# A change to a kernel

A Trainium2 kernel in raw Bass. Each change is traced through the code before it is run; then its result is given, and at the end why.

## The inputs

From the reference program:

~~~python
kernel_name = 'mk_adaln_d2_jaxref_r8_5e7a4c'
~~~

The reference program's inputs, by name, type and shape:

~~~text
L0_attn_x: float32 [8, 512, 128]
L0_attn_Wq: float32 [128, 1024]
L0_attn_Wk: float32 [128, 256]
L0_attn_Wv: float32 [128, 256]
L0_attn_Wo: float32 [1024, 128]
L0_ffn_w_gate: float32 [352, 128]
L0_ffn_w_up: float32 [352, 128]
L0_ffn_w_down: float32 [128, 352]
L0_c: float32 [8, 128]
L0_wmod: float32 [128, 768]
L1_attn_Wq: float32 [128, 128]
L1_attn_bq: float32 [128]
L1_attn_Wk: float32 [128, 128]
L1_attn_bk: float32 [128]
L1_attn_Wv: float32 [128, 128]
L1_attn_bv: float32 [128]
L1_attn_Wo: float32 [128, 128]
L1_attn_bo: float32 [128]
L1_attn_rel_bias_table: float32 [32, 16]
L1_attn_grep_W: float32 [8, 8]
L1_attn_grep_b: float32 [8]
L1_attn_grep_a: float32 [1, 16, 1, 1]
L1_ffn_w_gate: float32 [352, 128]
L1_ffn_w_up: float32 [352, 128]
L1_ffn_w_down: float32 [128, 352]
L1_c: float32 [8, 128]
L1_wmod: float32 [128, 768]
~~~

## The kernel

This version passes the check below. Parts that the changes do not touch are left out, as marked.

~~~python
from contextlib import ExitStack
import numpy as np
import concourse.bass as bass
from concourse import mybir
F32 = mybir.dt.float32
BF16 = mybir.dt.bfloat16
FP16 = mybir.dt.float16
I32 = mybir.dt.int32
ALU = mybir.AluOpType
ACT = mybir.ActivationFunctionType
X = mybir.AxisListType.X
B, L, D = 8, 512, 128
QT = L // 128
TILES = B * QT
H0, KV0, DH0 = 16, 4, 64
G0 = H0 // KV0
# ... lines 17 to 22 stand in the diff
            return ex.enter_context(nc.sbuf_tensor(f"{tag}_{name}", shape, dt))
        def psb(name, shape, dt=F32):
            return ex.enter_context(nc.psum_tensor(f"{tag}_{name}", shape, dt))
        def sem(name):
            return ex.enter_context(nc.semaphore(f"{tag}_{name}"))
        c_sb = tsb("c", [B, D])
# ... lines 29 to 37 left out
        loaded, exped, silu_ok, tr_ok, ct_ok = sem("loaded"), sem("exped"), sem("silu"), sem("tr"), sem("ct")
        mt_ok, bc_ok, bc_used, chain = sem("mt"), sem("bc"), sem("bcu"), sem("chain")
        block = ex.enter_context(nc.Block())
        @block.sync
        def _(sp):
            sp.dma_start(c_sb[:], c).then_inc(loaded, 16)
            sp.dma_start(w[:], wmod).then_inc(loaded, 16)
        @block.scalar
        def _(act):
            act.wait_ge(loaded, 32)
            nc.scalar.activation(e_sb[:], c_sb[:], ACT.Exp, scale=-1.0).then_inc(exped, 1)
            for b in range(B):
                act.wait_ge(bc_ok, b + 1)
                nc.scalar.activation(out_bc[:, b, :, :], pM[:, b % 2, :].rearrange("p (a d) -> p a d", d=D),
                                     ACT.Copy).then_inc(bc_used, 1)
# ... lines 53 to 67 left out
        def _(dve):
# ... lines 69 to 76 left out
            nc.vector.tensor_tensor(s_sb[:], c_sb[:], e_sb[:], ALU.mult).then_inc(silu_ok, 1)
            dve.wait_ge(tr_ok, 1)
            nc.vector.tensor_copy(cT[:], pT[:, 0:B]).then_inc(ct_ok, 1)
            nc.vector.tensor_copy(cB[:], pT[:, 0:B].unsqueeze(2).to_broadcast([D, B, 128])).then_inc(ct_ok, 1)
# ... lines 81 to 85 left out
            for g in (0, 3):
                link(nc.vector.tensor_scalar(sgn[:], out_bc[:, :, g, :], 0.0, 2.0, ALU.is_ge, ALU.mult))
# ... lines 88 to 90 left out
                link(nc.vector.scalar_tensor_tensor(out=out_bc[:, :, g, :], in0=sgn[:], scalar=-1.0,
                                                    in1=mag[:], op0=ALU.add, op1=ALU.mult))
FIRST, LAST = -7, 66
LOOP_FROM, PERIOD, ROUNDS = 3, 16, 3
def pipeline():
    steps = {}
    for s in range(FIRST, LAST + 1):
        def pair(p):
            return 0 <= p < B * PAIRS
        def seq(off):
            b, r = divmod(s - off, 8)
            return b if r == 0 and 0 <= b < B else None
        slots = [[] for _ in range(8)]
        if pair(s):
            for kt in range(QT):
# ... lines 106 to 113 stand in the diff
            slots[3].append(("RS", s + 3))
# ... lines 115 to 121 stand in the diff
        if pair(s - 1):
            for n, k in enumerate((2, 3, 4, 5, 6, 6, 7, 7)):
                slots[k].append(("D", s - 1, n // 4, n % 4))
        if pair(s):
            for n, k in enumerate((1, 1, 3, 3, 5, 5, 7, 7)):
                slots[k].append(("L", s, n // 2, n % 2))
        if (b := seq(-7)) is not None:
            slots[5].append(("LN", b, 0))
            slots[6].append(("LN", b, 1))
# ... lines 131 to 136 stand in the diff
                slots[3 + m].append(("K", b, m, 1))
                slots[5 + m].append(("KS", b, m))
                slots[6 + m].append(("KH", b, m))
                slots[7].append(("KL", b, m))
        if (b := seq(-4)) is not None:
            slots[5].append(("V", b, 0))
            slots[6].append(("V", b, 1))
        steps[s] = [it for sl in slots for it in sl]
    return steps
def layer0_attention(nc, x_sb, modT, mod_bc, ident, dram):
    steps = pipeline()
    job, rope = {}, {}
    for s in range(FIRST, LAST + 1):
        for it in steps[s]:
            if it[0] in ("A", "K", "B", "M", "O", "V", "HT", "W"):
# ... lines 152 to 157 stand in the diff
    with ExitStack() as ex:
        def sb(name, shape, dt=F32):
            return ex.enter_context(nc.sbuf_tensor(f"a0_{name}", shape, dt))
        def psb(name, shape, dt=F32):
# ... lines 162 to 170 stand in the diff
        ident16 = sb("ident16", [128, 128], FP16)
        half = sb("half", [128, QT])
        eps = sb("eps", [128, QT])
        stats = sb("stats", [128, QT, 6])
        mv = sb("mv", [128, QT, 2])
# ... lines 176 to 190 stand in the diff
        nmx = sb("nmx", [128, 2, 8])
# ... lines 192 to 197 stand in the diff
        oT = sb("oT", [128, PAIRS, L])
        yg = sb("yg", [128, QT, D])
        ps_s = psb("ps_s", [128, 2, 2, L])
# ... lines 201 to 213 stand in the diff
        o_done, o_rec, on_done, oT_done, wo_done, yg_done, x_done = (
            sem(n) for n in ("od", "orec", "ond", "otd", "wod", "ygd", "xd"))
        block = ex.enter_context(nc.Block())
        LO_ENGINE = ["pool"] * 6 + ["dve"] * 2
        N_DVE = LO_ENGINE.count("dve")
        N_POOL = 8 - N_DVE
        class Turn:
            def __init__(self, eng, i):
                self.eng, self.i = eng, i
            def wait(self, s, value, per_turn):
                if self.i is not None:
                    self.eng.wait_ge(s, self.i * per_turn + value)
                elif value > 0:
                    self.eng.wait_ge(s, value)
            def pairs(self, s, count, per_pair):
                self.wait(s, count * per_pair, PERIOD * per_pair)
            def seqs(self, s, count, per_seq):
                self.wait(s, count * per_seq, 2 * per_seq)
            def jobs(self, s2, n, more):
                self.wait(s2[n % 2], n // 2 + more, JOBS16 // 2)
            def earlier(self, n, m):
                if n % 2 != m % 2:
# ... lines 236 to 243 stand in the diff
            for s in range(FIRST, LOOP_FROM):
                for it in steps[s]:
                    item(Turn(eng, None), it)
            with eng.Fori(0, ROUNDS) as i:
                t = Turn(eng, i)
                for s in range(LOOP_FROM, LOOP_FROM + PERIOD):
                    for it in steps[s]:
                        item(t, it)
            for s in range(LOOP_FROM + PERIOD * ROUNDS, LAST + 1):
                for it in steps[s]:
                    item(Turn(eng, None), it)
        def x_tile(t, b, qt):
            if t.i is None:
                return x_sb[:, QT * b + qt, :]
            return x_sb[:, bass.ds(t.i * (2 * QT) + (QT * b + qt), 1), :].rearrange("p a d -> p (a d)")
        def x_seq(t, b):
            if t.i is None:
                return x_sb[:, QT * b:QT * (b + 1), :]
# ... lines 262 to 268 stand in the diff
            def item(t, it):
                kind = it[0]
                if kind == "RL":
                    p, r, sl = it[1], rope[it[1:]], it[1] % 4
# ... lines 273 to 300 stand in the diff
                n = job.get(it)
                bank = ps_m[:, n % 2, :] if n is not None else None
                if n is not None:
                    t.jobs(free, n, 0)
                if kind == "HT":
                    b = it[1]
                    t.seqs(ln_done, b + 1, QT)
                    for qt in range(QT):
                        last = nc.tensor.transpose(bank[:, qt * 128:(qt + 1) * 128], xhat[:, qt, :], ident[:])
# ... lines 310 to 340 stand in the diff
                    last = nc.tensor.transpose(bank[0:8, 0:64].bitcast(FP16), nmx16[:, p % 2, :], ident16[:])
                elif kind == "C":
                    p, kt = it[1:]
# ... lines 344 to 353 stand in the diff
                    last.then_inc(s_done, 1)
                elif kind == "D":
                    p, h, qt = it[1:]
                    b, j = divmod(p, PAIRS)
                    g = 2 * j // G0
                    if h == 0 and qt == 0:
                        t.pairs(lo_pool, p + 1, N_POOL)
                        t.pairs(lo_dve, p + 1, N_DVE)
                        t.jobs(free, job[("V", b, 1)], 1)
                    if qt == 0:
                        t.wait(on_done, 2 * (p - 1) + h + 1, 2 * PERIOD)
                    out = ps_o[:, h, qt * 65:qt * 65 + 65]
                    for kt in range(QT):
                        hi = probs[:, p % 2, kt, h, :].bitcast(BF16)[:, qt * 256 + 1:(qt + 1) * 256:2]
                        lo = p_lo[:, p % 2, kt, h, qt * 128:(qt + 1) * 128]
                        nc.tensor.matmul(out, hi, v_hi[:, b % 2, kt, g, 0:65], start=(kt == 0), stop=False)
                        nc.tensor.matmul(out[:, 0:DH0], hi, v_lo[:, b % 2, kt, g, :], start=False, stop=False)
                        last = nc.tensor.matmul(out, lo, v_hi[:, b % 2, kt, g, 0:65], start=False, stop=(kt == QT - 1))
                    if qt == QT - 1:
                        last.then_inc(o_done, 1)
                elif kind == "O":
                    p = it[1]
                    t.pairs(on_done, p + 1, 2)
                    for qt in range(QT):
                        last = nc.tensor.transpose(bank[:, qt * 128:(qt + 1) * 128], o_n[:, p % 2, qt, :], ident[:])
                elif kind == "W":
                    b = it[1]
                    t.earlier(n, job[("O", PAIRS * b + PAIRS - 1)])
                    for qt in range(QT):
                        for j in range(PAIRS):
                            last = nc.tensor.matmul(bank[:, qt * D:(qt + 1) * D], oT[:, j, qt * 128:(qt + 1) * 128],
                                                    wo[:, j, :], start=(j == 0), stop=(j == PAIRS - 1))
                if n is not None:
                    last.then_inc(full[n % 2], 1)
            run(pe, item)
        @block.scalar
# ... lines 390 to 395 stand in the diff
                if kind in ("HT", "V", "M", "O"):
                    bank = ps_m[:, n % 2, :]
                    t.jobs(full, n, 1)
                if kind == "HT":
# ... lines 400 to 412 stand in the diff
                    if kt == 0:
                        t.pairs(o_done, p - 1, 2)
                    nc.scalar.activation(probs[:, p % 2, kt, :, :], ps_s[:, kt % 2, :, :], ACT.Exp,
                                         scale=DH0 ** -0.5).then_inc(exp_done, 1)
# ... lines 417 to 424 stand in the diff
                    nc.scalar.activation(nmT[:, p % 2, :], bank[0:8, 0:64].bitcast(FP16),
                                         ACT.Copy).then_inc(free[n % 2], 1)
                elif kind == "O":
                    p = it[1]
                    b, j = divmod(p, PAIRS)
                    nc.scalar.activation(oT[:, j, :], bank, ACT.Copy).then_inc(free[n % 2], 1)
            run(act, item)
        @block.vector
        def _(dve):
# ... lines 434 to 441 stand in the diff
            last.then_inc(swapped, 1)
            def item(t, it):
                kind = it[0]
                n = job.get(it)
                if kind == "LN" and it[2] == 0:
                    b = it[1]
                    for qt in range(QT):
                        last = nc.vector.bn_stats(stats[:, qt, :], x_tile(t, b, qt))
                    nc.vector.drain()
                    for qt in range(QT):
                        last = nc.vector.bn_aggr(mv[:, qt, :], stats[:, qt, :])
                    last.then_inc(ln_agg, 1)
                elif kind == "LN" and it[2] == 2:
                    b = it[1]
                    t.seqs(ln_rstd, b + 1, 1)
                    if b >= 1:
                        t.jobs(full, job[("HT", b - 1)], 1)
                    for qt in range(QT):
                        nc.vector.tensor_scalar(xhat[:, qt, :], x_tile(t, b, qt), mv[:, qt, 0:1], rstd[:, qt:qt + 1],
                                                ALU.subtract, ALU.mult).then_inc(ln_done, 1)
                elif kind in ("A", "K"):
                    swap = it[-1]
                    r = rope[it[1:-1]]
                    t.jobs(full, n, 1)
                    if swap == 0:
                        t.ropes(rope_sum, r - 1, 1)
                    nc.vector.tensor_tensor((rs if swap else rc)[:, r % 2, :], ps_m[:, n % 2, :],
                                            (sin if swap else cos)[:], ALU.mult).then_inc(free[n % 2], 1)
# ... lines 470 to 490 stand in the diff
                    pr = probs[:, p % 2, kt, h, :]
                    nc.vector.tensor_tensor(p_lo[:, p % 2, kt, h, :], pr, pr.bitcast(BF16)[:, 1:2 * L:2],
                                            ALU.subtract).then_inc(lo_dve, 1)
                elif kind == "D" and it[3] == QT - 1:
                    p, h, _ = it[1:]
                    t.wait(o_done, 2 * p + h + 1, 2 * PERIOD)
                    out = ps_o[:, h, 0:QT * 65].rearrange("p (a c) -> p a c", c=65)
                    nc.vector.reciprocal(rsum[:, h, :], out[:, :, DH0]).then_inc(o_rec, 1)
                    t.wait(o_rec, 2 * p + h + 1, 2 * PERIOD)
                    nc.vector.tensor_tensor(o_n[:, p % 2, :, h * DH0:(h + 1) * DH0], out[:, :, 0:DH0],
                                            rsum[:, h, :].unsqueeze(2).to_broadcast([128, QT, DH0]),
                                            ALU.mult).then_inc(on_done, 1)
                elif kind == "W":
                    b = it[1]
                    t.jobs(full, n, 1)
                    bi = t.seq_index(b)
                    ga = mod_bc[:, b:b + 1, 0, :] if t.i is None else mod_bc[:, bass.ds(bi, 1), 0, :]
                    nc.vector.tensor_tensor(yg[:], ps_m[:, n % 2, :].rearrange("p (a d) -> p a d", d=D),
                                            ga.to_broadcast([128, QT, D]), ALU.mult).then_inc(free[n % 2], 1)
            run(dve, item)
        @block.gpsimd
# ... lines 512 to 518 stand in the diff
                    b = it[1]
                    t.seqs(ln_agg, b + 1, 1)
                    nc.gpsimd.tensor_tensor(veps[:], mv[:, :, 1], eps[:], ALU.add).then_inc(ln_eps, 1)
                    t.seqs(ln_eps, b + 1, 1)
                    nc.gpsimd.tensor_tensor(rstd[:], veps[:], half[:], ALU.pow).then_inc(ln_rstd, 1)
                elif kind in ("RS", "KS"):
                    key = it[1:]
                    r = rope[key]
                    t.jobs(free, job[("A" if kind == "RS" else "K",) + key + (1,)], 1)
                    t.ropes(rope_lo, r - 1, 1)
                    nc.gpsimd.tensor_tensor(rot[:, r % 2, :], rc[:, r % 2, :], rs[:, r % 2, :],
                                            ALU.add).then_inc(rope_sum, 1)
# ... lines 531 to 538 stand in the diff
                    pr = probs[:, p % 2, kt, h, :]
                    nc.gpsimd.tensor_tensor(p_lo[:, p % 2, kt, h, :], pr, pr.bitcast(BF16)[:, 1:2 * L:2],
                                            ALU.subtract).then_inc(lo_pool, 1)
                elif kind == "W":
                    b = it[1]
                    t.jobs(free, job[it], 1)
# ... lines 545 to 548 left out
KB, NB = D // BLK, INNER // BLK
# ... lines 550 to 556 left out
def fp4_scales(eng, x, amax, scale, rinv):
    eng.tensor_reduce(amax, x, axis=X, op=ALU.max, apply_absolute_value=True)
    eng.drain()
    eng.tensor_scalar(scale, amax, 1.0 / 6.0, TINY, ALU.mult, ALU.max)
    eng.drain()
    eng.reciprocal(amax, scale)
    eng.drain()
    eng.tensor_scalar(rinv, amax, TIE_DOWN, None, ALU.mult)
    eng.drain()
def ffn_weights(nc, ex, ident, dram, tag, w_gu, w_dn):
    with ExitStack() as e2:
# ... lines 568 to 577 left out
        def _(sp):
            sp.wait_ge(zeroed, 1)
            for a, name in ((0, "w_gate"), (1, "w_up")):
                sp.dma_start(wf[:, 3 * a * D:(3 * a + 2) * D].rearrange("p (t k) -> p t k", k=D),
                             dram[name][0:256, :].rearrange("(t p) k -> p t k", p=128)).then_inc(loaded, 16)
                sp.dma_start(wf[0:96, (3 * a + 2) * D:(3 * a + 3) * D],
                             dram[name][256:INNER, :]).then_inc(loaded, 16)
            sp.dma_start(wf[:, 6 * D:], dram["w_down"]).then_inc(loaded, 16)
        @block.vector
        def _(dve):
# ... lines 588 to 591 left out
            nc.vector.tensor_tensor(wr[:], w[:], sc[:, 2, :].unsqueeze(2).to_broadcast([128, n, BLK]), ALU.mult)
            nc.vector.drain()
            nc.vector.tensor_scalar(wm[:].bitcast(I32), wr[:].bitcast(I32), EXPONENT, None, ALU.bitwise_and)
            nc.vector.drain()
            nc.vector.tensor_scalar(wm[:], wm[:], MAGIC, MAGIC, ALU.mult, ALU.max)
            nc.vector.drain()
            nc.vector.tensor_tensor(wr[:], wr[:], wm[:], ALU.add)
            nc.vector.drain()
            nc.vector.tensor_tensor(wr[:], wr[:], wm[:], ALU.subtract)
            nc.vector.drain()
            nc.vector.tensor_tensor(w[:], wr[:], sc[:, 1, :].unsqueeze(2).to_broadcast([128, n, BLK]),
                                    ALU.mult).then_inc(quantized, 1)
        @block.tensor
        def _(pe):
            pe.wait_ge(quantized, 1)
            for a in range(2):
                for k, (k0, rows) in enumerate(K_TILES):
                    src = wf[0:rows, (3 * a + k) * D:(3 * a + k + 1) * D]
# ... lines 610 to 621 left out
def ffn(nc, x_sb, mod_bc, ident, dram, tag):
    with ExitStack() as ex:
        def sb(name, shape, dt=F32):
            return ex.enter_context(nc.sbuf_tensor(f"{tag}_{name}", shape, dt))
        def psb(name, shape):
            return ex.enter_context(nc.psum_tensor(f"{tag}_{name}", shape, F32))
        def sem(name):
            return ex.enter_context(nc.semaphore(f"{tag}_{name}"))
# ... lines 630 to 648 left out
        s2 = sb("s2", [128, 3, QT * NB])
# ... lines 650 to 658 left out
        (agg, rstd_ok, xhat_ok, r1_ok, c1_ok, n1_ok, q1_ok, hT_full, hT_read, gu_full, sig_ok, gu_read,
         r2_ok, c2_ok, n2_ok, q2_ok, t_full, t_read, y_full, y_read) = (
            sem(n) for n in ("agg rstd xhat r1 c1 n1 q1 htf htr guf sig gur "
# ... lines 662 to 667 left out
        def _(pe):
# ... lines 669 to 678 left out
            def turn(g, half):
# ... lines 680 to 682 left out
                for t in range(2):
                    n0 = (2 * half + t) * INNER
                    for k, (k0, rows) in enumerate(K_TILES):
                        dst = ps_t[0:rows, k // 2, (k % 2) * 256 + t * 128:(k % 2) * 256 + (t + 1) * 128]
# ... lines 687 to 716 left out
        def _(act):
# ... lines 718 to 720 left out
            for i in STEPS:
                if has(i):
                    sigmoid(i, 1)
                if has(i + 1):
                    act.wait_ge(r1_ok, i + 2)
                    nc.scalar.activation(c1[:], r1[:], ACT.Square, scale=CURVE).then_inc(c1_ok, 1)
                if has(i - 1):
                    for half in range(2):
# ... lines 729 to 733 left out
                        nc.scalar.activation(h2T[0:96, 2, :], ps_t[0:96, 1, 0:256], ACT.Copy).then_inc(t_read, 1)
                if has(i + 1):
                    act.wait_ge(hT_full, i + 2)
                    nc.scalar.activation(hqT[:], ps_h[:], ACT.Copy).then_inc(hT_read, 1)
                if has(i):
                    act.wait_ge(r2_ok, i + 1)
                    nc.scalar.activation(c2[:], r2[:], ACT.Square, scale=CURVE).then_inc(c2_ok, 1)
                if has(i + 1):
                    sigmoid(i + 1, 0)
                if has(i + 2):
                    act.wait_ge(rstd_ok, i + 3)
                    x = x_sb[:, QT * (i + 2):QT * (i + 3), :]
                    for t in range(QT):
                        nc.scalar.activation(xhat[:, t, :], x[:, t, :], ACT.Identity, bias=shift[:, t:t + 1],
                                             scale=rstd[:, t:t + 1]).then_inc(xhat_ok, 1)
        @block.vector
        def _(dve):
            def hidden(g, half):
                dve.wait_ge(sig_ok, 2 * g + half + 1)
                part = h2[:, 2 * half:2 * half + 2, :]
                nc.vector.tensor_tensor(part, sig[:], ps_gu[:, :, 0, 0:INNER], ALU.mult)
                nc.vector.drain()
                nc.vector.tensor_tensor(part, part, ps_gu[:, :, 1, 0:INNER], ALU.mult).then_inc(gu_read, 1)
            def scaled(x, r, s, n):
                nc.vector.tensor_reduce(s[:, 0, :], x, axis=X, op=ALU.max, apply_absolute_value=True)
                nc.vector.drain()
                nc.vector.tensor_scalar(s[:, 1, :], s[:, 0, :], -1.0 / 6.0, -TINY, ALU.mult, ALU.min)
                nc.vector.drain()
                nc.vector.reciprocal(s[:, 0, :], s[:, 1, :])
                nc.vector.drain()
                nc.vector.tensor_scalar(s[:, 2, :], s[:, 0, :], -TIE_DOWN, None, ALU.mult)
                nc.vector.drain()
                return nc.vector.tensor_tensor(r[:], x, s[:, 2, :].unsqueeze(2).to_broadcast([128, n, BLK]), ALU.mult)
            def negated_round(r, c):
# ... lines 768 to 770 left out
                nc.vector.drain()
                return nc.vector.scalar_tensor_tensor(out=rf, in0=cf, scalar=LIFT, in1=rf, op0=ALU.add,
                                                      op1=ALU.subtract)
            for i in STEPS:
                if has(i):
                    hidden(i, 0)
                if has(i + 1):
# ... lines 778 to 780 left out
                    nc.vector.drain()
                    nc.vector.tensor_tensor(h[:], h[:], mod_bc[:, g:g + 1, 1, :].to_broadcast([128, QT, D]), ALU.add)
                    nc.vector.drain()
# ... lines 784 to 791 left out
                if has(i):
                    nc.vector.drain()
                    if i >= 1:
                        dve.wait_ge(q2_ok, i)
                    scaled(h2[:].rearrange("p t (n k) -> p (t n) k", k=BLK), r2, s2, QT * NB).then_inc(r2_ok, 1)
                if has(i + 2):
# ... lines 798 to 800 left out
                    nc.vector.drain()
# ... lines 802 to 804 left out
                if has(i - 1):
# ... lines 806 to 808 left out
                    nc.vector.tensor_tensor(yg[:], ps_y[:], mod_bc[:, g:g + 1, 3, :].to_broadcast([128, QT, D]),
                                            ALU.mult).then_inc(y_read, 1)
                    nc.vector.drain()
# ... lines 812 to 816 left out
        def _(pool):
# ... lines 818 to 820 left out
            nc.gpsimd.drain()
            for i in STEPS:
                if has(i - 1):
# ... lines 824 to 827 left out
                    nc.gpsimd.tensor_tensor(q2[:], r2[:], s2[:, 1, :].unsqueeze(2).to_broadcast([128, QT * NB, BLK]),
                                            ALU.mult).then_inc(q2_ok, 1)
                if has(i + 1):
# ... lines 831 to 834 left out
                    nc.gpsimd.tensor_tensor(q1[:], r1[:], s1[:, 1, :].unsqueeze(2).to_broadcast([128, QT * KB, BLK]),
                                            ALU.mult).then_inc(q1_ok, 1)
                if has(i + 2):
# ... lines 838 to 841 left out
                    nc.gpsimd.drain()
# ... lines 843 to 845 left out
                    nc.gpsimd.drain()
                    nc.gpsimd.tensor_tensor(shift[:], negm[:], rstd[:], ALU.mult).then_inc(rstd_ok, 1)
# ... lines 848 to 851 left out
def layer1_attention(nc, x_sb, modT, mod_bc, ident, dram):
    tag = "a1"
    with ExitStack() as ex:
        def sb(name, shape, dt=F32):
            return ex.enter_context(nc.sbuf_tensor(f"{tag}_{name}", shape, dt))
        def sem(name):
            return ex.enter_context(nc.semaphore(f"{tag}_{name}"))
# ... lines 859 to 863 left out
        bias = sb("bias", [128, B, B, H1])
        grep_a = sb("grep_a", [128, H1])
        with ExitStack() as e2:
# ... lines 867 to 884 left out
            def _(sp):
# ... lines 886 to 896 left out
                for dst, src in loads:
                    sp.dma_start(dst, src).then_inc(loaded, 16)
            @block.vector
            def _(dve):
# ... lines 901 to 904 left out
                nc.vector.drain()
# ... lines 906 to 935 left out
        hT = sb("hT", [D, B, 128])
# ... lines 937 to 953 left out
        (agg, rstd_ok, xhat_ok, h_full, h_read, q_full, q_read, eg_ok, s_mul_pool, s_mul_dve, s_sum, score_ok, prob_ok,
         p_mul_pool, p_mul_dve, p_sum, on_ok, o_full, o_read, y_full, qkv_used) = (
            sem(n) for n in "agg rstd xhat hf hr qf qr eg smp smd ss sc pr pmp pmd ps on of or yf qu".split())
# ... lines 957 to 973 left out
        def _(pe):
            with pe.Fori(0, QT) as i:
                def after(s, n, per):
                    pe.wait_ge(s, i * per + n)
# ... lines 978 to 1004 left out
        def _(act):
            with act.Fori(0, QT) as i:
                def after(s, n, per):
                    act.wait_ge(s, i * per + n)
                after(h_full, 1, 1)
                for b in range(B):
                    nc.scalar.activation(hT[:, b, :], ps_h[:, b, :], ACT.Identity, bias=modT[:, 0, b:b + 1],
                                         scale=modT[:, 1, b:b + 1]).then_inc(h_read, 1)
                for b in range(B):
                    after(q_full, b + 1, B)
                    nc.scalar.activation(qkvg[:, b, :], ps_q[:, b % 2, 0:NW], ACT.Copy).then_inc(q_read, 1)
                after(q_read, B, B)
                nc.scalar.activation(eg[:].rearrange("p b c h -> p b (c h)"), qkvg[:, :, 3 * D:NW], ACT.Exp,
                                     scale=-1.0).then_inc(eg_ok, 1)
# ... lines 1019 to 1021 left out
                nc.scalar.activation(oT[:], ps_y[:], ACT.Copy).then_inc(o_read, 1)
        @block.gpsimd
        def _(pool):
            nc.gpsimd.memset(consts[:, 0, :], -0.5)
            nc.gpsimd.memset(consts[:, 1, :], LN_EPS)
            nc.gpsimd.drain()
            with pool.Fori(0, QT) as i:
                def after(s, n, per):
                    pool.wait_ge(s, i * per + n)
                after(agg, 1, 1)
                nc.gpsimd.tensor_tensor(veps[:], mv[:, :, 1], consts[:, 1, :], ALU.add)
                nc.gpsimd.drain()
# ... lines 1034 to 1045 left out
        def _(dve):
            with dve.Fori(0, QT) as i:
                def after(s, n, per):
                    dve.wait_ge(s, i * per + n)
# ... lines 1050 to 1052 left out
                nc.vector.drain()
# ... lines 1054 to 1063 left out
                nc.vector.drain()
                nc.vector.reciprocal(eg[:], eg[:])
                nc.vector.drain()
                nc.vector.tensor_tensor(gate[:], eg[:, :, 1, :], grep_a[:].unsqueeze(1).to_broadcast([128, B, H1]),
                                        ALU.mult)
                nc.vector.drain()
                nc.vector.scalar_tensor_tensor(out=gate[:], in0=gate[:], scalar=-1.0, in1=eg[:, :, 0, :],
                                               op0=ALU.add, op1=ALU.mult)
                nc.vector.drain()
                nc.vector.tensor_scalar(gate[:], gate[:], 2.0, None, ALU.add)
                nc.vector.drain()
# ... lines 1075 to 1092 left out
                nc.vector.drain()
                nc.vector.tensor_reduce(mx[:], score[:].rearrange("p t s h -> p t h s"), axis=X, op=ALU.max)
                nc.vector.drain()
                nc.vector.tensor_tensor(score[:], score[:], mx[:].unsqueeze(2).to_broadcast([128, B, B, H1]),
                                        ALU.subtract).then_inc(score_ok, 1)
# ... lines 1098 to 1104 left out
                nc.vector.drain()
                after(p_sum, B, B)
                nc.vector.tensor_tensor(o_n[:].rearrange("p t (h d) -> p t h d", d=DH1),
                                        ps_o[:].rearrange("p t (h d) -> p t h d", d=DH1),
                                        den[:].unsqueeze(3).to_broadcast([128, B, H1, DH1]), ALU.mult).then_inc(on_ok, 1)
                after(y_full, 1, 1)
                nc.vector.tensor_tensor(yg[:], ps_y[:], mod_bc[:, :, 0, :], ALU.mult)
                nc.vector.drain()
                nc.vector.tensor_tensor(x, x, yg[:], ALU.add)
                nc.vector.drain()
def program(nc, t, out):
    with ExitStack() as ex:
        def sb(name, shape, dt=F32):
            return ex.enter_context(nc.sbuf_tensor(name, shape, dt))
# ... lines 1119 to 1122 left out
        with ExitStack() as e2:
# ... lines 1124 to 1126 left out
            def _(sp):
                sp.dma_start(ident[:], t["ident"]).then_inc(x_in, 16)
                sp.dma_start(x_sb[:], t["x"].rearrange("b (t p) d -> p (b t) d", p=128)).then_inc(x_in, 16)
                sp.wait_ge(x_in, 32)
        modulation(nc, ex, sb, t["c0"], t["wmod0"], modT, mod_bc, ident, "m0")
        layer0_attention(nc, x_sb, modT, mod_bc, ident, dict(
            wq=t["wq0"], wk=t["wk0"], wv=t["wv0"], wo=t["wo0"], cos=t["cos"], sin=t["sin"]))
        ffn(nc, x_sb, mod_bc, ident, dict(w_gate=t["wg0"], w_up=t["wu0"], w_down=t["wd0"]), "f0")
        modulation(nc, ex, sb, t["c1"], t["wmod1"], modT, mod_bc, ident, "m1")
        layer1_attention(nc, x_sb, modT, mod_bc, ident, dict(
            wq=t["wq1"], wk=t["wk1"], wv=t["wv1"], wo=t["wo1"], bq=t["bq1"], bk=t["bk1"], bv=t["bv1"], bo=t["bo1"],
            table=t["table"], gw=t["gw"], gb=t["gb"], ga=t["ga"], mask=t["mask"]))
        ffn(nc, x_sb, mod_bc, ident, dict(w_gate=t["wg1"], w_up=t["wu1"], w_down=t["wd1"]), "f1")
        with ExitStack() as e2:
# ... lines 1141 to 1143 left out
            def _(sp):
                sp.dma_start(out.rearrange("b (t p) d -> p (b t) d", p=128), x_sb[:]).then_inc(stored, 16)
                sp.wait_ge(stored, 16)
# ... lines 1147 to 1150 left out
    "bq1": "L1_attn_bq", "bk1": "L1_attn_bk", "bv1": "L1_attn_bv", "bo1": "L1_attn_bo",
    "table": "L1_attn_rel_bias_table", "gw": "L1_attn_grep_W", "gb": "L1_attn_grep_b", "ga": "L1_attn_grep_a",
    "wg1": "L1_ffn_w_gate", "wu1": "L1_ffn_w_up", "wd1": "L1_ffn_w_down", "c1": "L1_c", "wmod1": "L1_wmod",
}
def tables():
# ... lines 1156 to 1163 stand in the diff
            "mask": np.repeat(np.eye(H1, dtype=np.float32), DH1, axis=0)}
def kernel(**inputs):
    import concourse.bacc as bacc
    from concourse.bass_utils import run_bass_kernel_spmd
    nc = bacc.Bacc("TRN2", target_bir_lowering=False, num_devices=1)
    arrays = {k: np.ascontiguousarray(inputs[v]) for k, v in NAMES.items()}
    arrays["gw"] = np.ascontiguousarray(np.tile(arrays["gw"].T, (H1, 1)))
# ... lines 1171 to 1173 left out
    out = nc.dram_tensor("out_x", (B, L, D), F32, kind="ExternalOutput").ap()
# ... lines 1175 to 1177 left out
~~~

## The check

Each version is built for the chip and then run in the instruction-level simulator with its race detector on. The run must end, and the outputs must be finite and agree with the reference within bounds. A version can fail by a data race, a semaphore race, a deadlock, NaN or inf, wrong values, a read of memory that it has not written, or a refusal by the build. The simulator fills memory that was never written with NaN and refuses most reads of bytes that still belong to an earlier tile.

## Change 1, to the kernel above

~~~diff
--- before.py
+++ after.py
@@ -17,6 +17,8 @@
 PAIRS = H0 // 2
 LN_EPS = 1e-5
 SHIFT = 1024.0
+WSCALE = 1024.0
+NR = 4
 def modulation(nc, ctx, sb, c, wmod, out_t, out_bc, ident, tag):
     with ExitStack() as ex:
         def tsb(name, shape, dt=F32):
@@ -106,8 +108,10 @@
                 slots[2 * kt].append(("C", s, kt))
         if (b := seq(10)) is not None:
             slots[0].append(("W", b))
+        if pair(s + 1):
+            slots[0].append(("MX", s + 1))
         if pair(s - 2):
-            slots[0].append(("O", s - 2))
+            slots[2].append(("O", s - 2))
         if pair(s + 3):
             slots[1].append(("A", s + 3, 0))
             slots[2].append(("A", s + 3, 1))
@@ -115,7 +119,7 @@
             slots[4].append(("RH", s + 3))
             slots[5].append(("RL", s + 3))
         if pair(s + 1):
-            slots[1].append(("M", s + 1))
+            slots[3].append(("M", s + 1))
         if pair(s + 2):
             for i in range(8):
                 slots[i].append(("B", s + 2, i))
@@ -131,6 +135,7 @@
             slots[7].append(("LN", b, 2))
         if (b := seq(-6)) is not None:
             slots[4].append(("HT", b))
+            slots[5].append(("HL", b))
         if (b := seq(-5)) is not None:
             for m in range(2):
                 slots[3 + m].append(("K", b, m, 0))
@@ -152,6 +157,7 @@
                 job[it] = len(job)
             if it[0] in ("RS", "KS"):
                 rope[it[1:]] = len(rope)
+    ropes_in_order = list(rope)
     JOBS16 = job[("O", LOOP_FROM - 2 + PERIOD)] - job[("O", LOOP_FROM - 2)]
     ROPE16 = rope[(LOOP_FROM + 3 + PERIOD,)] - rope[(LOOP_FROM + 3,)]
     assert JOBS16 % 2 == 0 and ROPE16 % 2 == 0
@@ -162,9 +168,12 @@
             return ex.enter_context(nc.psum_tensor(f"a0_{name}", shape, dt))
         def sem(name):
             return ex.enter_context(nc.semaphore(f"a0_{name}"))
-        wq = sb("wq", [D, 2, H0 * DH0])
-        wk = sb("wk", [D, 2, KV0 * DH0])
-        wv = sb("wv", [D, KV0 * DH0])
+        wq_hi = sb("wq_hi", [D, 2, H0 * DH0], FP16)
+        wq_lo = sb("wq_lo", [D, 2, H0 * DH0], FP16)
+        wk_hi = sb("wk_hi", [D, 2, KV0 * DH0], FP16)
+        wk_lo = sb("wk_lo", [D, 2, KV0 * DH0], FP16)
+        wv_hi = sb("wv_hi", [D, KV0 * DH0], FP16)
+        wv_lo = sb("wv_lo", [D, KV0 * DH0], FP16)
         wo = sb("wo", [128, PAIRS, D])
         cos = sb("cos", [128, L])
         sin = sb("sin", [128, L])
@@ -176,15 +185,17 @@
         veps = sb("veps", [128, QT])
         rstd = sb("rstd", [128, QT])
         xhat = sb("xhat", [128, QT, D])
-        hT = sb("hT", [D, 2, L])
+        hT = sb("hT", [D, L])
+        hT_hi = sb("hT_hi", [D, 2, L], FP16)
+        hT_lo = sb("hT_lo", [D, 2, L], FP16)
         rc = sb("rc", [128, 2, L])
         rs = sb("rs", [128, 2, L])
         rot = sb("rot", [128, 2, L])
-        rhi = sb("rhi", [128, 2, L], FP16)
-        rlo = sb("rlo", [128, 2, L], FP16)
-        q_hl = sb("q_hl", [128, 4, 2, L], FP16)
-        q_hm = sb("q_hm", [DH0 + 1, 4, 2, L], FP16)
-        k_hh = sb("k_hh", [128, 2, KV0, L], FP16)
+        rhi = sb("rhi", [128, NR, L], FP16)
+        rlo = sb("rlo", [128, NR, L], FP16)
+        qq = sb("qq", [128, 4, 2, 2, L], FP16)
+        q_hl, q_hm = qq[:, :, 0, :, :], qq[0:DH0 + 1, :, 1, :, :]
+        kk = sb("kk", [128, 2, KV0, 3, L], FP16)
         k_l1 = sb("k_l1", [DH0 + 1, 2, KV0, L], FP16)
         v_hi = sb("v_hi", [128, 2, QT, KV0, 66], FP16)
         v_lo = sb("v_lo", [128, 2, QT, KV0, DH0], FP16)
@@ -192,6 +203,9 @@
         nmx16 = sb("nmx16", [128, 2, 8], FP16)
         nmT = sb("nmT", [8, 2, 128], FP16)
         probs = sb("probs", [128, 2, QT, 2, L])
+        wq = probs[:, 0, 0, :, :].rearrange("p h l -> p (h l)")
+        wk = probs[:, 0, 1, 0, 0:KV0 * DH0]
+        wv = probs[:, 0, 1, 0, KV0 * DH0:2 * KV0 * DH0]
         p_lo = sb("p_lo", [128, 2, QT, 2, L], FP16)
         rsum = sb("rsum", [128, 2, QT])
         o_n = sb("o_n", [128, 2, QT, 128])
@@ -201,13 +215,14 @@
         ps_o = psb("ps_o", [128, 2, 512])
         ps_m = psb("ps_m", [128, 2, 512])
         loaded, ready = sem("loaded"), sem("ready")
-        swapped = sem("swapped")
+        swapped, w_hi_done = sem("swapped"), sem("whi")
         full = [sem("full0"), sem("full1")]
         free = [sem("free0"), sem("free1")]
         ln_stat, ln_agg, ln_eps, ln_rstd, ln_done = (sem(n) for n in ("lnst", "lnag", "lnep", "lnrs", "lnx"))
         ht_done, v_hi_done, v_done = sem("ht"), sem("vhi"), sem("vd")
         rope_mul, rope_sum, rope_hi, rope_lo = sem("rmul"), sem("rsum"), sem("rhi"), sem("rlo")
-        rope_sent = [sem("rsent0"), sem("rsent1")]
+        q_sent = [sem(f"qsent{k}") for k in range(4)]
+        k_sent = [sem("ksent0"), sem("ksent1")]
         mx_done, mx16_done, mT_done = sem("mx"), sem("mx16"), sem("mT")
         m_sent = [sem("msent0"), sem("msent1")]
         s_done, exp_done, lo_pool, lo_dve = sem("sdone"), sem("edone"), sem("lop"), sem("lod")
@@ -236,8 +251,14 @@
                     self.jobs(free, m, 1)
             def ropes(self, s, count, per):
                 self.wait(s, count * per, ROPE16 * per)
-            def ropes2(self, s2, r, more, per):
-                self.wait(s2[r % 2], (r // 2 + more) * per, ROPE16 // 2 * per)
+            def q_rows(self, p):
+                self.wait(q_sent[p % 4], (p // 4 + 1) * 64, PERIOD // 4 * 64)
+            def k_rows(self, b, m):
+                self.wait(k_sent[m], (b + 1) * 96, 2 * 96)
+            def rows_of(self, r):
+                if r >= 0:
+                    key = ropes_in_order[r]
+                    (self.q_rows if len(key) == 1 else self.k_rows)(*key)
             def seq_index(self, b):
                 return b if self.i is None else self.i * 2 + b
         def run(eng, item):
@@ -262,7 +283,7 @@
             return x_sb[:, bass.ds(t.i * (2 * QT) + QT * b, QT), :]
         @block.sync
         def _(sp):
-            for dst, src in ((wq[:, 0, :], dram["wq"]), (wk[:, 0, :], dram["wk"]), (wv[:], dram["wv"]),
+            for dst, src in ((wq, dram["wq"]), (wk, dram["wk"]), (wv, dram["wv"]),
                              (wo[:], dram["wo"].rearrange("(j p) n -> p j n", p=128)),
                              (cos[:], dram["cos"]), (sin[:], dram["sin"])):
                 sp.dma_start(dst, src).then_inc(loaded, 16)
@@ -273,28 +294,29 @@
                     t.ropes(rope_lo, r + 1, 1)
                     for h in range(2):
                         rows = slice(DH0 * h, DH0 * (h + 1))
-                        sp.dma_start(q_hl[0:DH0, sl, h, :], rhi[rows, r % 2, :]).then_inc(rope_sent[r % 2], 16)
-                        sp.dma_start(q_hl[DH0:128, sl, h, :], rlo[rows, r % 2, :]).then_inc(rope_sent[r % 2], 16)
-                        sp.dma_start(q_hm[0:DH0, sl, h, :], rhi[rows, r % 2, :]).then_inc(rope_sent[r % 2], 16)
+                        sp.dma_start(qq[0:DH0, sl, :, h, :], rhi[rows, r % NR:r % NR + 1, :].to_broadcast([DH0, 2, L])
+                                     ).then_inc(q_sent[p % 4], 16)
+                        sp.dma_start(qq[DH0:128, sl, 0, h, :], rlo[rows, r % NR, :]).then_inc(q_sent[p % 4], 16)
                 elif kind == "KL":
                     b, m = it[1:]
                     r, par = rope[it[1:]], it[1] % 2
                     t.ropes(rope_lo, r + 1, 1)
                     for h in range(2):
                         rows, g = slice(DH0 * h, DH0 * (h + 1)), 2 * m + h
-                        sp.dma_start(k_hh[0:DH0, par, g, :], rhi[rows, r % 2, :]).then_inc(rope_sent[r % 2], 16)
-                        sp.dma_start(k_hh[DH0:128, par, g, :], rhi[rows, r % 2, :]).then_inc(rope_sent[r % 2], 16)
-                        sp.dma_start(k_l1[0:DH0, par, g, :], rlo[rows, r % 2, :]).then_inc(rope_sent[r % 2], 16)
+                        hi = rhi[rows, r % NR:r % NR + 1, :].to_broadcast([DH0, 2, L])
+                        sp.dma_start(kk[0:DH0, par, g, 0:2, :], hi).then_inc(k_sent[m], 16)
+                        sp.dma_start(kk[DH0:128, par, g, 0:3:2, :], hi).then_inc(k_sent[m], 16)
+                        sp.dma_start(k_l1[0:DH0, par, g, :], rlo[rows, r % NR, :]).then_inc(k_sent[m], 16)
                 elif kind == "M":
                     p = it[1]
                     t.jobs(free, job[it], 1)
-                    sp.dma_start(q_hm[DH0:DH0 + 1, p % 4, :, :].rearrange("o h (a c) -> o (h a) c", c=128),
+                    sp.dma_start(qq[DH0:DH0 + 1, p % 4, 1, :, :].rearrange("o h (a c) -> o (h a) c", c=128),
                                  nmT[:, p % 2, :]).then_inc(m_sent[p % 2], 16)
             run(sp, item)
         @block.tensor
         def _(pe):
             pe.wait_ge(loaded, 96)
-            pe.wait_ge(ready, 5)
+            pe.wait_ge(ready, 7)
             pe.wait_ge(swapped, 1)
             def item(t, it):
                 kind = it[0]
@@ -310,31 +332,39 @@
                 elif kind == "A":
                     p, swap = it[1:]
                     b, j = divmod(p, PAIRS)
-                    t.earlier(n, job[("HT", b)])
-                    last = nc.tensor.matmul(bank, wq[:, swap, j * 128:(j + 1) * 128], hT[:, b % 2, :],
-                                            start=True, stop=True)
+                    t.seqs(ht_done, b + 1, 1)
+                    hi, lo = (w[:, swap, j * 128:(j + 1) * 128] for w in (wq_hi, wq_lo))
+                    nc.tensor.matmul(bank, hi, hT_hi[:, b % 2, :], start=True, stop=False)
+                    nc.tensor.matmul(bank, hi, hT_lo[:, b % 2, :], start=False, stop=False)
+                    last = nc.tensor.matmul(bank, lo, hT_hi[:, b % 2, :], start=False, stop=True)
                 elif kind == "K":
                     b, m, swap = it[1:]
-                    t.earlier(n, job[("HT", b)])
-                    last = nc.tensor.matmul(bank, wk[:, swap, m * 128:(m + 1) * 128], hT[:, b % 2, :],
-                                            start=True, stop=True)
+                    t.seqs(ht_done, b + 1, 1)
+                    hi, lo = (w[:, swap, m * 128:(m + 1) * 128] for w in (wk_hi, wk_lo))
+                    nc.tensor.matmul(bank, hi, hT_hi[:, b % 2, :], start=True, stop=False)
+                    nc.tensor.matmul(bank, hi, hT_lo[:, b % 2, :], start=False, stop=False)
+                    last = nc.tensor.matmul(bank, lo, hT_hi[:, b % 2, :], start=False, stop=True)
                 elif kind == "V":
                     b, v = it[1:]
                     for k in range(2):
                         qt = 2 * v + k
-                        last = nc.tensor.matmul(bank[:, k * 256:(k + 1) * 256], hT[:, b % 2, qt * 128:(qt + 1) * 128],
-                                                wv[:], start=True, stop=True)
+                        hi, lo = (w[:, b % 2, qt * 128:(qt + 1) * 128] for w in (hT_hi, hT_lo))
+                        part = bank[:, k * 256:(k + 1) * 256]
+                        nc.tensor.matmul(part, hi, wv_hi[:], start=True, stop=False)
+                        nc.tensor.matmul(part, hi, wv_lo[:], start=False, stop=False)
+                        last = nc.tensor.matmul(part, lo, wv_hi[:], start=False, stop=True)
                 elif kind == "B":
                     p, i = it[1:]
                     b, j = divmod(p, PAIRS)
                     h, qt = divmod(i, QT)
+                    r = rope[(p,)]
                     if i == 0:
-                        t.ropes2(rope_sent, rope[(p,)], 1, 96)
+                        t.ropes(rope_hi, r + 1, 1)
                         if j == 0:
                             for m in range(2):
-                                t.ropes2(rope_sent, rope[(b, m)], 1, 96)
-                    last = nc.tensor.matmul(bank, q_hl[:, p % 4, h, qt * 128:(qt + 1) * 128],
-                                            k_hh[:, b % 2, 2 * j // G0, :], start=True, stop=True)
+                                t.k_rows(b, m)
+                    last = nc.tensor.matmul(bank, rhi[:, r % NR, qt * 128:(qt + 1) * 128],
+                                            kk[:, b % 2, 2 * j // G0, 1 + h, :], start=True, stop=True)
                 elif kind == "M":
                     p = it[1]
                     t.pairs(mx16_done, p + 1, 1)
@@ -344,10 +374,11 @@
                     b, j = divmod(p, PAIRS)
                     g = 2 * j // G0
                     if kt == 0:
+                        t.q_rows(p)
                         t.wait(m_sent[p % 2], (p // 2 + 1) * 16, PERIOD // 2 * 16)
                     t.wait(exp_done, 4 * p + kt - 1, 4 * PERIOD)
                     for h in range(2):
-                        nc.tensor.matmul(ps_s[:, kt % 2, h, :], k_hh[:, b % 2, g, kt * 128:(kt + 1) * 128],
+                        nc.tensor.matmul(ps_s[:, kt % 2, h, :], kk[:, b % 2, g, 0, kt * 128:(kt + 1) * 128],
                                          q_hl[:, p % 4, h, :], start=True, stop=False)
                         last = nc.tensor.matmul(ps_s[:, kt % 2, h, :], k_l1[:, b % 2, g, kt * 128:(kt + 1) * 128],
                                                 q_hm[:, p % 4, h, :], start=False, stop=True)
@@ -390,6 +421,8 @@
         def _(act):
             act.wait_ge(loaded, 96)
             nc.scalar.activation(ident16[:], ident[:], ACT.Copy).then_inc(ready, 1)
+            for whole, hi in ((wq, wq_hi[:, 0, :]), (wk, wk_hi[:, 0, :]), (wv, wv_hi[:])):
+                nc.scalar.activation(hi, whole, ACT.Copy, scale=WSCALE).then_inc(w_hi_done, 1)
             def item(t, it):
                 kind = it[0]
                 n = job.get(it)
@@ -400,13 +433,14 @@
                     b = it[1]
                     bi = t.seq_index(b)
                     col = (lambda k: modT[:, k, b:b + 1]) if t.i is None else (lambda k: modT[:, k, bass.ds(bi, 1)])
-                    nc.scalar.activation(hT[:, b % 2, :], bank, ACT.Identity, bias=col(0),
-                                         scale=col(1)).then_inc(free[n % 2], 1)
+                    t.seqs(ht_done, b, 1)
+                    nc.scalar.activation(hT_hi[:, b % 2, :], bank, ACT.Identity, bias=col(0), scale=col(1))
+                    nc.scalar.activation(hT[:], bank, ACT.Identity, bias=col(0), scale=col(1)).then_inc(free[n % 2], 1)
                 elif kind == "V":
                     b, v = it[1:]
                     nc.scalar.activation(v_hi[:, b % 2, 2 * v:2 * v + 2, :, 0:DH0],
                                          bank.rearrange("p (a g d) -> p a g d", a=2, d=DH0),
-                                         ACT.Copy).then_inc(v_hi_done, 1)
+                                         ACT.Copy, scale=1.0 / WSCALE).then_inc(v_hi_done, 1)
                 elif kind == "C":
                     p, kt = it[1:]
                     t.wait(s_done, 4 * p + kt + 1, 4 * PERIOD)
@@ -417,8 +451,15 @@
                 elif kind in ("RH", "KH"):
                     r = rope[it[1:]]
                     t.ropes(rope_sum, r + 1, 1)
-                    t.ropes2(rope_sent, r, 0, 96)
-                    nc.scalar.activation(rhi[:, r % 2, :], rot[:, r % 2, :], ACT.Copy).then_inc(rope_hi, 1)
+                    t.rows_of(r - NR)
+                    nc.scalar.activation(rhi[:, r % NR, :], rot[:, r % 2, :], ACT.Copy).then_inc(rope_hi, 1)
+                elif kind == "MX":
+                    p = it[1]
+                    t.jobs(free, job[("B", p, 7)], 1)
+                    if p >= 2:
+                        t.jobs(full, job[("M", p - 2)], 1)
+                    nc.scalar.activation(nmx16[:, p % 2, :], nmx[:, p % 2, :], ACT.Copy,
+                                         scale=1.0 / SHIFT).then_inc(mx16_done, 1)
                 elif kind == "M":
                     p = it[1]
                     t.wait(m_sent[p % 2], p // 2 * 16, PERIOD // 2 * 16)
@@ -434,8 +475,16 @@
             n_link = [0]
             nc.vector.memset(k_l1[DH0:DH0 + 1, :, :, :], SHIFT).then_inc(ready, 1)
             nc.vector.memset(v_hi[:, :, :, :, DH0:DH0 + 1], 1.0).then_inc(ready, 1)
+            nc.vector.memset(kk[DH0:128, :, :, 1, :], 0.0).then_inc(ready, 1)
+            nc.vector.memset(kk[0:DH0, :, :, 2, :], 0.0).then_inc(ready, 1)
             dve.wait_ge(loaded, 96)
-            for w, heads in ((wq, H0), (wk, KV0)):
+            dve.wait_ge(w_hi_done, 3)
+            for whole, hi, lo in ((wq, wq_hi[:, 0, :], wq_lo[:, 0, :]), (wk, wk_hi[:, 0, :], wk_lo[:, 0, :]),
+                                  (wv, wv_hi[:], wv_lo[:])):
+                nc.vector.scalar_tensor_tensor(out=lo, in0=whole, scalar=WSCALE, in1=hi, op0=ALU.mult,
+                                               op1=ALU.subtract)
+            nc.vector.drain()
+            for w, heads in ((wq_hi, H0), (wq_lo, H0), (wk_hi, KV0), (wk_lo, KV0)):
                 w4 = w[:].rearrange("p s (h a c) -> p s h a c", h=heads, a=2)
                 for a in range(2):
                     last = nc.vector.tensor_copy(w4[:, 1, :, a, :], w4[:, 0, :, 1 - a, :])
@@ -470,21 +519,20 @@
                 elif kind == "V":
                     b, v = it[1:]
                     t.wait(v_hi_done, 2 * b + v + 1, 4)
-                    nc.vector.tensor_tensor(v_lo[:, b % 2, 2 * v:2 * v + 2, :, :],
-                                            ps_m[:, n % 2, :].rearrange("p (a g d) -> p a g d", a=2, d=DH0),
-                                            v_hi[:, b % 2, 2 * v:2 * v + 2, :, 0:DH0], ALU.subtract
-                                            ).then_inc(free[n % 2], 1)
+                    for k in range(2):
+                        last = nc.vector.scalar_tensor_tensor(
+                            out=v_lo[:, b % 2, 2 * v + k, :, :],
+                            in0=ps_m[:, n % 2, k * 256:(k + 1) * 256].rearrange("p (g d) -> p g d", d=DH0),
+                            scalar=1.0 / WSCALE, in1=v_hi[:, b % 2, 2 * v + k, :, 0:DH0],
+                            op0=ALU.mult, op1=ALU.subtract)
+                    last.then_inc(free[n % 2], 1)
                 elif kind == "B":
                     p, i = it[1:]
+                    if i == 0:
+                        t.pairs(mx16_done, p - 1, 1)
                     t.jobs(full, n, 1)
                     nc.vector.tensor_reduce(nmx[:, p % 2, i:i + 1], ps_m[:, n % 2, :], axis=X, op=ALU.max,
                                             negate=True).then_inc(free[n % 2], 1)
-                    if i == 7:
-                        t.jobs(free, n, 1)
-                        if p >= 2:
-                            t.jobs(full, job[("M", p - 2)], 1)
-                        nc.vector.tensor_scalar(nmx16[:, p % 2, :], nmx[:, p % 2, :], 1.0 / SHIFT, None,
-                                                ALU.mult).then_inc(mx16_done, 1)
                 elif kind == "L" and LO_ENGINE[2 * it[2] + it[3]] == "dve":
                     p, kt, h = it[1:]
                     t.wait(exp_done, 4 * p + kt + 1, 4 * PERIOD)
@@ -512,7 +560,7 @@
         def _(pool):
             nc.gpsimd.memset(eps[:], LN_EPS).then_inc(ready, 1)
             nc.gpsimd.memset(half[:], -0.5).then_inc(ready, 1)
-            pool.wait_ge(ready, 5)
+            pool.wait_ge(ready, 7)
             def item(t, it):
                 kind = it[0]
                 if kind == "LN" and it[2] == 1:
@@ -531,8 +579,13 @@
                 elif kind in ("RL", "KL"):
                     r = rope[it[1:]]
                     t.ropes(rope_hi, r + 1, 1)
-                    nc.gpsimd.tensor_tensor(rlo[:, r % 2, :], rot[:, r % 2, :], rhi[:, r % 2, :],
+                    nc.gpsimd.tensor_tensor(rlo[:, r % NR, :], rot[:, r % 2, :], rhi[:, r % NR, :],
                                             ALU.subtract).then_inc(rope_lo, 1)
+                elif kind == "HL":
+                    b = it[1]
+                    t.jobs(free, job[("HT", b)], 1)
+                    nc.gpsimd.tensor_tensor(hT_lo[:, b % 2, :], hT[:], hT_hi[:, b % 2, :],
+                                            ALU.subtract).then_inc(ht_done, 1)
                 elif kind == "L" and LO_ENGINE[2 * it[2] + it[3]] == "pool":
                     p, kt, h = it[1:]
                     t.wait(exp_done, 4 * p + kt + 1, 4 * PERIOD)
@@ -1156,8 +1209,8 @@
     inv = (np.float32(1.0) / np.float32(10000.0) ** (np.arange(0, DH0, 2, dtype=np.float32) / np.float32(DH0)))
     freqs = np.arange(L, dtype=np.float32)[:, None] * inv.astype(np.float32)[None, :]
     emb = np.concatenate([freqs, freqs], axis=-1)
-    cos = np.tile(np.cos(emb).T, (2, 1)).astype(np.float32)
-    sin = np.sin(emb).T.astype(np.float32).copy()
+    cos = np.tile(np.cos(emb).T, (2, 1)).astype(np.float32) / np.float32(WSCALE)
+    sin = np.sin(emb).T.astype(np.float32) / np.float32(WSCALE)
     sin[:DH0 // 2] *= -1
     sin = np.tile(sin, (2, 1))
     return {"ident": np.eye(128, dtype=np.float32), "cos": cos, "sin": sin,
~~~

### Trace

1. The diff, in order.
 - Constants WSCALE=1024 and NR=4.
 - `pipeline()`: a new MX item in slot 0, O moved to slot 2, M moved to slot 3, and HL in slot 5 after HT.
 - `ropes_in_order` is added.
 - Weights become fp16 hi/lo pairs, with the fp32 `wq`, `wk`, `wv` views laid over `probs`.
 - hT is single, with two-deep `hT_hi`/`hT_lo`; rhi/rlo go four deep; `qq` and `kk` replace q_hl/q_hm/k_hh.
 - Semaphores `w_hi_done`, `q_sent[4]`, `k_sent[2]` replace `rope_sent`; `q_rows`, `k_rows`, `rows_of` are added.
 - SP: broadcast DMAs. PE: three-term A, K, V, with B reading rhi directly.
 - ACT: weight split, two HT writes, MX. DVE: memsets, lo weights, V, B. Pool: HL.
 - cos and sin are divided by 1024.

2. SBUF, in bytes per partition. Weights 8192+2048+1024=11264; wo, cos, sin 8192; ident16 256; half, eps, stats, mv, veps, rstd 192; xhat 2048; three hT buffers 6144; rc, rs, rot 12288; rhi, rlo 8192; qq 16384; kk 24576; k_l1 8192; v_hi 4224; v_lo 4096; nmx, nmx16, nmT 608; probs 32768; p_lo 16384; rsum 32; o_n 4096; oT 16384; yg 2048. That is 178368. Outside stand x_sb 16384, ident 512, mod_bc 16384 and modT, about 64; their declarations are left out. The sum is near 211712, against 208 KiB = 212992, the usable size the Trainium skill's SBUF page gives as approximate. About 1.2 KiB remain: tight, but it fits.

3. Do the weights in `probs` survive long enough? The views cover `probs[:,0,0]` (1024 floats) and `probs[:,0,1,0]` (256+256), disjoint. ACT reads them after `loaded` 96; DVE reads them after `w_hi_done` 3, drains, and its last copy increments `swapped`. The first exp write, C(0,0), waits s_done from PE, and PE waited `swapped`. That chain closes it, and it carries wv_hi and wv_lo to PE too.

4. `ready` should reach 7: ACT 1, DVE 2+2 memsets, pool 2. It does. The kk zeros cover rows 64-127 of index 1 and rows 0-63 of index 2; DMAs fill rows 0-63 of indices 0,1 and rows 64-127 of 0,2. Every byte PE reads has a writer. With full rhi as stationary, `1 + h` selects head h. B now omits q's lo part, but it only supplies a softmax shift, so the quotient stands.

5. DMA counts. RL issues two DMAs for each of two heads: 64, matching `(p // 4 + 1) * 64`, and four pairs per class per trip give 256. KL issues six: 96, matching. Shapes are [64,2,512] on both sides, the middle source step being zero. Can p+4's increments meet the wait for p? RL(p+4) hangs on A(p+4), issued by PE at step p+1, after C(p) has waited on q_sent. ACT's `rows_of(r - NR)` for that class comes before the RH that releases the DMA. No mixing.

6. rhi slot reuse. Ropes: K(0,*) are 0,1; RS0..RS5 are 2..7; step 3 gives RS6=8, K(1,0)=9, K(1,1)=10; RS7=11, RS8=12. ROPE16=20, divisible by 4, so `r % NR` holds over trips. In trip 1, r=28 looks to 24=RS18, which is RS2 plus 16, as the static key says. PE's B also reads rhi: r=12 (pair 8, step 5) overwrites slot 0 used by B(6) at step 4. A(8) is issued by PE at step 5 behind B(6,7), then full, DVE, rope_sum, ACT. The skill's TensorE page says matmuls complete in program order. Tightest case r=11 at step 4 overwrites RS5, whose B(5) ran at step 3. Ordered. rlo inherits the order through rope_hi.

7. HT buffers. ACT writes hT_hi, then hT, and increments free on the second; the PSUM page calls the ScalarE queue strict FIFO, and the semaphore rides on the later engine instruction. HL waits that free, then ht_done. HT(b) waits ht_done b, so hT is not overwritten under HL(b-1). The older hT_hi/hT_lo pair, b-2, was last read by A(8b-9) at step 8b-12, before PE's HT(b) at 8b-6. K at 8b-5 waits ht_done b+1, and V at 8b-4 follows it on PE.

8. MX. It waits free of B(p,7) (previous step's last job), then full of M(p-2), and writes nmx16. DVE's next use of that nmx buffer waits mx16_done p-1, so MX(p-2) has read it; PE's M waits p+1. Is `job[("M", p - 2)]` periodic? At s=3 it names M(2) from step 1, two steps back. Step 2 has no W, but step 18 does (b=1). So in trip 1 the wait names M(18)+1, one job too late. That job is PE's next one, at step 17, while MX runs at step 19; its completion implies M(18)'s, and it depends on nothing in step 19. Later, not earlier: harmless. For s=4, M(3) lies after W's place in step 2, exact.

9. Deadlock. JOBS16 is 32+128+16+16+8+4+2+2=208, even. At step s, ACT runs C(s,0), MX(s+1), O(s-2), M(s+1), RH. MX needs DVE's step s-1, whose L items need exps ACT finished in step s-1 and whose D items need PE's step s-1. O needs on_done from step s-1; PE's M in slot 3 needs MX from slot 0. SP's M precedes RL, and ACT's M precedes RH likewise. RH waits rows sent at least two steps before. Every edge points backward.

10. The M row goes to `qq[64:65, p%4, 1]`, disjoint from the row DMAs on rows 0-63 and on half 0. C(p-4) reads of the same slot precede A(p) on PE, which RL(p) follows through rope_lo.

11. Values. Weights are scaled by 1024, cos and sin by 1/1024, and V by 1/1024 on ACT and in the DVE multiply. The dropped lo·lo term is about 2^-22. V's two halves share a bank, but the first group ends before the second `start=True`, which clears bits, not data. DVE's V instructions take one PSUM input each. The unfinished fp16 range is no concern unless weights exceed 64.

12. Weighed up: the riskiest new access is B's direct read of rhi against RH four ropes later, closed by A's place after B on PE and `t.ropes(rope_sum, r + 1, 1)`. The remaining doubt is the narrow SBUF margin with some declarations left out. The forecast is that the version builds, ends and agrees.

Verdict before the run: it passes the check (chance of passing: 83 in 100).

### Result

The version passed the check. It also gave the right result on a Trainium2 chip.

## Why change 1 passed

A near version failed with a data race:

~~~text
RaceCondition: Serialization hazard (Pool instruction with Q7 core 4 writing SBUF partitions 64-79 then Pool instruction with Q7 core 0 writing SBUF partitions 64-79): the earlier instruction is Pool instruction #6 and engine Pool is only synchronized with Pool instructions through #4 when the current instruction issues; two Q7 cores both reading, or both writing, the same 16 SBUF partitions at the same time can corrupt data and hang the Pool engine (seen on trn2 hardware). Make the Pool engine wait for the earlier instruction's completion before it issues the current one.
Earlier instruction:
[cut]
~~~

From that version to this one:

~~~diff
--- before.py
+++ after.py
@@ -222,5 +222,5 @@
         ht_done, v_hi_done, v_done = sem("ht"), sem("vhi"), sem("vd")
         rope_mul, rope_sum, rope_hi, rope_lo = sem("rmul"), sem("rsum"), sem("rhi"), sem("rlo")
-        q_sent = [sem("qsent0"), sem("qsent1")]
+        q_sent = [sem(f"qsent{k}") for k in range(4)]
         k_sent = [sem("ksent0"), sem("ksent1")]
         mx_done, mx16_done, mT_done = sem("mx"), sem("mx16"), sem("mT")
@@ -253,5 +253,5 @@
                 self.wait(s, count * per, ROPE16 * per)
             def q_rows(self, p):
-                self.wait(q_sent[p % 2], (p // 2 + 1) * 64, PERIOD // 2 * 64)
+                self.wait(q_sent[p % 4], (p // 4 + 1) * 64, PERIOD // 4 * 64)
             def k_rows(self, b, m):
                 self.wait(k_sent[m], (b + 1) * 96, 2 * 96)
@@ -296,6 +296,6 @@
                         rows = slice(DH0 * h, DH0 * (h + 1))
                         sp.dma_start(qq[0:DH0, sl, :, h, :], rhi[rows, r % NR:r % NR + 1, :].to_broadcast([DH0, 2, L])
-                                     ).then_inc(q_sent[p % 2], 16)
-                        sp.dma_start(qq[DH0:128, sl, 0, h, :], rlo[rows, r % NR, :]).then_inc(q_sent[p % 2], 16)
+                                     ).then_inc(q_sent[p % 4], 16)
+                        sp.dma_start(qq[DH0:128, sl, 0, h, :], rlo[rows, r % NR, :]).then_inc(q_sent[p % 4], 16)
                 elif kind == "KL":
                     b, m = it[1:]
@@ -476,4 +476,6 @@
             nc.vector.memset(k_l1[DH0:DH0 + 1, :, :, :], SHIFT).then_inc(ready, 1)
             nc.vector.memset(v_hi[:, :, :, :, DH0:DH0 + 1], 1.0).then_inc(ready, 1)
+            nc.vector.memset(kk[DH0:128, :, :, 1, :], 0.0).then_inc(ready, 1)
+            nc.vector.memset(kk[0:DH0, :, :, 2, :], 0.0).then_inc(ready, 1)
             dve.wait_ge(loaded, 96)
             dve.wait_ge(w_hi_done, 3)
@@ -559,6 +561,4 @@
             nc.gpsimd.memset(eps[:], LN_EPS).then_inc(ready, 1)
             nc.gpsimd.memset(half[:], -0.5).then_inc(ready, 1)
-            nc.gpsimd.memset(kk[DH0:128, :, :, 1, :], 0.0).then_inc(ready, 1)
-            nc.gpsimd.memset(kk[0:DH0, :, :, 2, :], 0.0).then_inc(ready, 1)
             pool.wait_ge(ready, 7)
             def item(t, it):
~~~

The easiest place to break is the clearing of the unused halves of `kk`. B reads all 128 rows of `kk[:, b % 2, 2 * j // G0, 1 + h, :]`, so rows 64-127 of index 1 and rows 0-63 of index 2 must be zero, and some engine must write them. Here Vector does, with `nc.vector.memset(kk[DH0:128, :, :, 1, :], 0.0)` and its twin.

The near version issued both on Pool, straight after the memsets of `eps` and `half`. Those start at partition 0, so core 4 writes partitions 64-79. An operand starting at `DH0` = 64 is counted from there, so core 0 writes 64-79. That matches the message's two cores. The pair is likely the `half` memset (#6) and the first `kk` memset; the message's listing is cut. No wait stood between them.

The deciding rule, from the message: two Q7 cores must not write the same 16 partitions at once, though the bytes differ. The Trainium skill's GPSIMD page gives the cause: consecutive Pool instructions are no barrier between cores.

`eps` and `half` remain on Pool, both starting at partition 0, so each core keeps its own partitions. The printed new Pool work, HL's `hT_lo`, also starts at 0. `ready` still reaches 7, and PE waits for it.

The trace in hindsight. The forecast was right. Steps 3 to 8 closed the buffer reuse, and step 4 came nearest the real risk: it counted seven increments of `ready` and found a writer for every byte of `kk`. It did not ask why those memsets are on Vector, nor how Pool's cores divide an operand starting at partition 64; no step examined that.

The sums recount: 178368 and 211712 bytes, 208 jobs and 20 ropes per 16 steps.

Step 2 rested on left-out declarations of `x_sb`, `mod_bc` and `modT`; the result settles that the kernel fits. Step 9's claim that every edge points backward was asserted more than traced; the run ended, which settles it. Step 11's open fp16 range is settled for the tested inputs only.

To carry over. When a change adds a memset of part of the partitions, check which engine issues it: on Pool, writing an operand that starts at partition 64 right after one that starts at 0 and reaches past partition 64 puts two cores on the same 16 partitions unless a wait or an explicit drain separates them.
